# Sharing of the transposed-adjacency copies between the scalar and vector engines, epilogue step schedule of the first attention layer, and the score limit that selects the second layer's path

A Trainium2 kernel in raw Bass, reviewed for correctness before it was run.

## The reference

~~~python
import numpy as np
import jax
import jax.numpy as jnp
def _softmax(x, axis=-1):
    return jax.nn.softmax(x, axis=axis)
def _gelu(x):
    return jax.nn.gelu(x, approximate=True)
def _silu(x):
    return jax.nn.silu(x)
def _sigmoid(x):
    return jax.nn.sigmoid(x)
def _layernorm(x, axis=-1, eps=1e-05):
    m = jnp.mean(x, axis=axis, keepdims=True)
    v = jnp.var(x, axis=axis, keepdims=True)
    return (x - m) / jnp.sqrt(v + eps)
def _scatter_add(tgt, idx, src, axis=0):
    return tgt.at[idx].add(src)
def _segment_sum(src, seg, n):
    return jax.ops.segment_sum(src, seg, n)
kernel_name = 'mk_adj_preln_d2_adj_r2_79a6ce'
def setup_inputs(seed: int=0):
    np.random.seed(seed)
    _w = jnp.asarray
    def _rec_inputs():
        import jax
        import jax.numpy as jnp
        _gk = jax.random.key(seed)
        x = -0.000929 + 1 * jax.random.normal(jax.random.fold_in(_gk, 1), (4096, 128), jnp.float32)
        _w = (1.0 + jnp.arange(4096, dtype=jnp.float32)) ** (-0.5)
        _w = _w / _w.mean()
        _pij = jnp.clip(0.000488281 * _w[:, None] * _w[None, :], 0.0, 1.0)
        _a = jax.random.uniform(jax.random.fold_in(_gk, 2), (4096, 4096)) < _pij
        _af = _a.astype(jnp.float32)
        adj = _af
        return (x, adj)
    x, adj = _rec_inputs()
    def _L0_gnn_setup():
        import jax, jax.numpy as jnp
        import numpy as np
        N_BLOCKS = 16
        BLOCK = 256
        N = N_BLOCKS * BLOCK
        E = 128
        LAYER_NUM = 2
        NEG = -9000000000000000.0
        def _build_adj():
            filter_num = [BLOCK] * N_BLOCKS
            adj = np.zeros((N, N), dtype=np.float32)
            row = last = filter_num[0]
            for num in filter_num:
                adj[row:row + num, row - last:row] = 1.0
                row += num
                last = num
            np.fill_diagonal(adj, 0.0)
            return adj
        def _gat_layer(h, adj, W, b):
            n, e = h.shape
            att = jnp.matmul(h, h.T) / jnp.sqrt(jnp.asarray(e, h.dtype))
            A = jnp.where(adj > 0, att, jnp.asarray(NEG, h.dtype))
            A = jax.nn.softmax(A, axis=1)
            d = jnp.arange(n)
            A = A * 0.5
            A = A.at[d, d].add(0.5)
            nf1 = jnp.sum(adj[:, 0] != 0)
            mask = d < nf1
            A = jnp.where(mask[:, None], 0.0, A)
            A = A.at[d, d].set(jnp.where(mask, 1.0, A[d, d]))
            h_new = jnp.matmul(h, W.T) + b
            return jax.nn.relu(jnp.matmul(A, h_new))
        key = jax.random.key(seed)
        k_h, k_w0, k_w1 = jax.random.split(key, 3)
        h = jax.random.normal(k_h, (N, E), dtype=jnp.float32)
        adj = jnp.asarray(_build_adj())
        s = 1.0 / np.sqrt(E)
        W0 = jax.random.normal(k_w0, (E, E), dtype=jnp.float32) * s
        b0 = jnp.zeros((E,), dtype=jnp.float32)
        W1 = jax.random.normal(k_w1, (E, E), dtype=jnp.float32) * s
        b1 = jnp.zeros((E,), dtype=jnp.float32)
        return {'h': h, 'adj': adj, 'W0': W0, 'b0': b0, 'W1': W1, 'b1': b1}
    _L0_gnn_all = _L0_gnn_setup()
    _L0_gnn_in = {k: v for k, v in _L0_gnn_all.items() if k in ('W0', 'b0', 'W1', 'b1')}
    del _L0_gnn_all
    def _L1_gnn_setup():
        import jax, jax.numpy as jnp
        import numpy as np
        N = 4096
        D_IN = 128
        D_OUT = 128
        key = jax.random.key(seed)
        k1, k2, k3, k4 = jax.random.split(key, 4)
        x = jax.random.normal(k1, (N, D_IN), dtype=jnp.float32)
        adj = jax.random.uniform(k2, (N, N), dtype=jnp.float32)
        W = jax.random.normal(k3, (D_OUT, D_IN), dtype=jnp.float32) * (1.0 / np.sqrt(D_IN))
        b = jax.random.normal(k4, (D_OUT,), dtype=jnp.float32) * 0.01
        return {'x': x, 'adj': adj, 'W': W, 'b': b}
    _L1_gnn_all = _L1_gnn_setup()
    _L1_gnn_in = {k: v for k, v in _L1_gnn_all.items() if k in ('W', 'b')}
    del _L1_gnn_all
    return {'x': x, 'adj': adj, 'L0_gnn_W0': _L0_gnn_in['W0'], 'L0_gnn_b0': _L0_gnn_in['b0'], 'L0_gnn_W1': _L0_gnn_in['W1'], 'L0_gnn_b1': _L0_gnn_in['b1'], 'L1_gnn_W': _L1_gnn_in['W'], 'L1_gnn_b': _L1_gnn_in['b']}
def reference(x, adj, L0_gnn_W0, L0_gnn_b0, L0_gnn_W1, L0_gnn_b1, L1_gnn_W, L1_gnn_b):
    import jax
    import jax.numpy as jnp
    def _L0_gnn_ref(h, adj, W0, b0, W1, b1):
        import jax, jax.numpy as jnp
        import numpy as np
        N_BLOCKS = 16
        BLOCK = 256
        N = N_BLOCKS * BLOCK
        E = 128
        LAYER_NUM = 2
        NEG = -9000000000000000.0
        def _build_adj():
            filter_num = [BLOCK] * N_BLOCKS
            adj = np.zeros((N, N), dtype=np.float32)
            row = last = filter_num[0]
            for num in filter_num:
                adj[row:row + num, row - last:row] = 1.0
                row += num
                last = num
            np.fill_diagonal(adj, 0.0)
            return adj
        def _gat_layer(h, adj, W, b):
            n, e = h.shape
            att = jnp.matmul(h, h.T) / jnp.sqrt(jnp.asarray(e, h.dtype))
            A = jnp.where(adj > 0, att, jnp.asarray(NEG, h.dtype))
            A = jax.nn.softmax(A, axis=1)
            d = jnp.arange(n)
            A = A * 0.5
            A = A.at[d, d].add(0.5)
            nf1 = jnp.sum(adj[:, 0] != 0)
            mask = d < nf1
            A = jnp.where(mask[:, None], 0.0, A)
            A = A.at[d, d].set(jnp.where(mask, 1.0, A[d, d]))
            h_new = jnp.matmul(h, W.T) + b
            return jax.nn.relu(jnp.matmul(A, h_new))
        x = _gat_layer(h, adj, W0, b0)
        x = _gat_layer(x, adj, W1, b1)
        return x
    def _L1_gnn_ref(x, adj, W, b):
        import jax, jax.numpy as jnp
        import numpy as np
        N = 4096
        D_IN = 128
        D_OUT = 128
        a_hat = adj + jnp.eye(adj.shape[0], dtype=adj.dtype)
        d_inv_sqrt = jnp.sum(a_hat, axis=1) ** (-0.5)
        a_norm = a_hat * d_inv_sqrt[:, None] * d_inv_sqrt[None, :]
        out = a_norm @ x
        out = out @ W.T + b
        return out
    h = jnp.maximum(_layernorm(x, axis=-1), 0.0)
    x = x + _L0_gnn_ref(h, adj, L0_gnn_W0, L0_gnn_b0, L0_gnn_W1, L0_gnn_b1)
    h = jnp.maximum(_layernorm(x, axis=-1), 0.0)
    x = x + _L1_gnn_ref(h, adj, L1_gnn_W, L1_gnn_b)
    return x
_drawn_inputs = setup_inputs
def setup_inputs(seed=0):
    import zlib
    import numpy as np
    out = dict(_drawn_inputs(seed))
    spreads = {'L0_gnn_b0': (0.0, 0.1), 'L0_gnn_b1': (0.0, 0.1)}
    factors = {'L1_gnn_b': 6.759}
    for name, (base, spread) in spreads.items():
        noise = np.random.default_rng([zlib.crc32(name.encode()), seed]).standard_normal(out[name].shape)
        drawn = base * np.exp(spread * noise) if base else spread * noise
        out[name] = jnp.asarray(drawn.astype(out[name].dtype))
    for name, factor in factors.items():
        out[name] = (out[name] * factor).astype(out[name].dtype)
    return out
~~~

## The kernel before

This version passed the check below.

Parts that the change does not touch are left out, as marked.

~~~python
from contextlib import ExitStack
import concourse.bass as bass
from concourse import mybir
ALU = mybir.AluOpType
ACT = mybir.ActivationFunctionType
AX_X = mybir.AxisListType.X
F32 = mybir.dt.float32
F32R = mybir.dt.float32r
BF16 = mybir.dt.bfloat16
U8 = mybir.dt.uint8
U16 = mybir.dt.uint16
I32 = mybir.dt.int32
P = 128
EPS_LN = 1e-5
TINY = 2.0 ** -100
SAFE_SCORE = -1.0
def build(nc, x, adj, W0, b0, W1, b1, Wg, bg, out):
    N, E = x.shape
    assert E == P
    BW = 512
    NB = N // BW
    NJ = N // P
    UNITS = NJ // 2
    RT = BW // P
    CW = 512
    CPR = N // CW
    CHUNKS = RT * CPR
    PAIRS = 2
    AHEAD = 4
    SCALE = float(E) ** -0.5
    INV = 4
    EPI = INV + 4
    SLOTS = 4
    assert CHUNKS == 2 * UNITS and UNITS % PAIRS == 0 and NB % 2 == 0
    h1T_dram = nc.dram_tensor("h1T_scratch", [P, N], F32, kind="Internal").ap()
    x1_dram = nc.dram_tensor("x1_scratch", [N, E], F32, kind="Internal").ap()
    with ExitStack() as ctx:
        base = -(-nc.sbuf_base // 32) * 32
        at = {"next": base}
        SIZE = {F32: 4, F32R: 4, BF16: 2, U8: 1, U16: 2, I32: 4}
        def place(name, shape, dt, offset=None):
            n = SIZE[dt]
# ... lines 43 to 45 left out
            if offset is None:
                offset = at["next"]
                at["next"] += n
            return nc.alloc_sbuf_tensor_at(name, list(shape), dt, offset=offset), offset, offset + n
        adjT, adjT_at, _ = place("adjT", [P, NB, NJ, BW], U8)
        high, high_at, _ = place("high", [P, N], F32R)
# ... lines 52 to 112 left out
        def bank(name, shape):
            return ctx.enter_context(nc.psum_tensor(name, shape, F32))
# ... lines 115 to 117 left out
        pT = ctx.enter_context(nc.psum_tensor("pT", [P, 4, 2, P], BF16))
        def sem(name):
            return ctx.enter_context(nc.semaphore(name))
# ... lines 121 to 131 left out
        chunk_turned, chunk_summed = sem("chunk_turned"), sem("chunk_summed")
        kept_by_act, kept_by_dve = sem("kept_by_act"), sem("kept_by_dve")
        scores_ready = [sem(f"scores_ready{k}") for k in range(2)]
        exp_ready = [sem(f"exp_ready{k}") for k in range(2)]
# ... lines 136 to 164 left out
        def is_int(v):
            return isinstance(v, int)
        def wait(eng, s, value):
            if is_int(value):
                if value > 0:
                    eng.wait_ge(s, value)
            else:
                eng.wait_ge(s, value)
        def over_blocks(eng, body):
            body(0, 0, False, True)
            body(1, 1, True, True)
            with eng.Fori(1, NB // 2 - 1) as turn:
                body(turn * 2, 0, True, True)
                body(turn * 2 + 1, 1, True, True)
            body(NB - 2, 0, True, True)
            body(NB - 1, 1, True, False)
        def turned_unit(b, u, has_next):
            if u + AHEAD < UNITS:
                return b, u + AHEAD
            return (b + 1, u + AHEAD - UNITS) if has_next else None
        def one_by_one(eng, body):
            body(0, True)
            with eng.Fori(1, NB - 1) as b:
                body(b, True)
            body(NB - 1, False)
        def second_attention(eng, plain, guarded):
            eng.wait_ge(range_known, 1)
            safe = eng.value_load(all_safe[0:1, 0:1], min_val=0, max_val=1)
            with eng.If(safe == 1):
                plain()
            with eng.Else():
                guarded()
            eng.end_ifs()
        def kept_place(b, u):
            q, it = u // 2, 2 * (u % 2)
            if is_int(b):
                return adjT[:, b, 4 * q:4 * q + 4, it * P:(it + 2) * P]
            return adjT[:, bass.ds(b, 1), 4 * q:4 * q + 4, it * P:(it + 2) * P].rearrange("p a t i -> p (a t) i")
        turned = pT[:, :, :, :].rearrange("p t c i -> p t (c i)")
        def adj_unit(b, u):
            if is_int(b):
                return adjT[:, b, 2 * u:2 * u + 2, :]
            return adjT[:, bass.ds(b, 1), 2 * u:2 * u + 2, :].rearrange("p a t i -> p (a t) i")
        def adj_tile(b, t):
            if is_int(b):
                return adjT[:, b, t, :]
            return adjT[:, bass.ds(b, 1), t, :].rearrange("p a i -> p (a i)")
        def widened_by_act(b, t):
            return t % 2 == 1 and not (is_int(b) and b == 0)
        def widened_before(b, t):
            if is_int(b) and b == 0:
                return 0, t
            return b * (NJ // 2) - NJ // 2 + t // 2, b * (NJ // 2) + NJ // 2 + (t + 1) // 2
        def over_pairs(eng, body):
            for par in range(2):
                body(par, par)
            with eng.Fori(1, NB // 2) as turn:
                for par in range(2):
                    body(turn * 2 + par, par)
        GROUPS = NJ // 4
        LN = 4
        LT = NJ // LN
        def group_bank(grp):
            return pS[:, (grp // 2) % 2, grp % 2, :]
        def feat_bank(L, grp):
            return pAcc[:, grp % 2, :] if L == 0 else group_bank(grp)
        PROJECT, FINISH = 7, 12
        BATCH = ((0, (NB - 1) * RT), ((NB - 1) * RT, NB * RT))
# ... lines 233 to 235 left out
        def _(sp):
            def load_unit(b, u):
                q, it = u // 2, 2 * (u % 2)
                if u >= PAIRS or not is_int(b):
                    wait(sp, chunk_turned, b * UNITS + u - PAIRS + 1)
                    wait(sp, chunk_summed, b * UNITS + u - PAIRS + 1)
                rows = adj[bass.ds(b * BW + it * P, 2 * P), q * CW:(q + 1) * CW]
                sp.dma_start(chunk[:, u % PAIRS, :, :], rows.rearrange("(c p) j -> p c j", p=P))\
# ... lines 244 to 258 left out
            def load_x(b):
                wait(sp, x1_stored, b * 16)
                wait(sp, stats_made, b)
                sp.dma_start(x_block[:, :, :], x[bass.ds(b * BW, BW), :].rearrange("(t p) d -> p t d", p=P))\
                    .then_inc(x_block_loaded, 16)
# ... lines 264 to 292 left out
        def _(pool):
# ... lines 294 to 301 left out
            def add_self_loops(b):
                pool.wait_ge(prob_ready[1], (b + 1) * UNITS)
                wait(pool, self_loops, b)
                diags = [adjT[:, b, b * RT + t, t * P:(t + 1) * P] for t in range(RT)]
                for t in range(RT):
# ... lines 307 to 319 left out
            def guarded():
                for b in range(NB):
                    wait(pool, shifted, b * UNITS)
                    wait(pool, epi_step[1], b * EPI)
                    pool.wait_ge(row_max_step, (b + 1) * UNITS * 2)
                    nc.gpsimd.partition_all_reduce(max_all[:, :], row_max[:, :], P, bass.bass_isa.ReduceOp.max)\
# ... lines 326 to 336 left out
        def _(act):
# ... lines 338 to 345 left out
            act.dma_start(bg_all[:, :], bg.rearrange("(a d) -> a d", a=1).broadcast_to([P, P])).then_inc(bias_loaded, 16)
            def keep_unit(b, u):
                act.wait_ge(chunk_turned, b * UNITS + u + 1)
                nc.scalar.activation(kept_place(b, u), turned, ACT.Copy).then_inc(kept_by_act, 1)
            def sum_unit(b, u):
                act.wait_ge(chunk_loaded[u % PAIRS], 16 * (b * (UNITS // PAIRS) + u // PAIRS + 1))
                wait(act, chunk_summed, b * UNITS + u)
                for c in range(2):
                    last = nc.scalar.activation(junk[:, c, :], chunk[:, u % PAIRS, c, :], ACT.Copy,
# ... lines 355 to 367 left out
                nc.scalar.activation(high[:, grp * BW:(grp + 1) * BW], group_bank(grp), ACT.Relu).then_inc(high_ready, 1)
            sum_unit(0, 0)
            keep_unit(0, 0)
            x_root(0)
            act.wait_ge(w_turned, 3)
            for k in range(2):
                nc.scalar.activation(WT_high[:, k, :], pMisc[:, k * P:(k + 1) * P], ACT.Copy).then_inc(w_high_ready, 1)
            nc.scalar.activation(WgT[:, :], pMisc[:, 3 * P:4 * P], ACT.Copy).then_inc(w_high_ready, 1)
            x_root(1)
            high_of_x(0)
            high_of_x(1)
            x_root(2)
            high_of_x(2)
            high_of_x(3)
            x_root(3)
            feat_copy(0, 0)
            feat_copy(0, 1)
            high_of_x(4)
            high_of_x(5)
            feat_copy(0, 2)
            feat_copy(0, 3)
            high_of_x(6)
            high_of_x(7)
            sum_unit(0, 1)
            for grp in range(4, GROUPS):
                feat_copy(0, grp)
            sum_unit(0, 2)
            keep_unit(0, 2)
            sum_unit(0, 3)
            def epi_own(L, b):
                act.wait_ge(own_made[L], b + 1)
                wait(act, epi_step[L], b * EPI)
                nc.scalar.activation(tB[:, :], pMisc[:, :], ACT.Copy).then_inc(own_kept[L], 1)
            def epi_relu(L, b):
                act.wait_ge(epi_step[L], b * EPI + EPI)
                nc.scalar.activation(tC[:, :], tA[:, :], ACT.Relu, bias=bias_col[:, L:L + 1]).then_inc(relu_done[L], 1)
                if L == 0:
                    act.wait_ge(relu_done[L], b + 1)
                    if not (is_int(b) and b == NB - 1):
                        act.dma_start(h1T_dram[:, bass.ds(b * BW, BW)], tC[:, :]).then_inc(stored, 16)
                    nc.scalar.activation(tA[:, :], tC[:, :], ACT.Square).then_inc(square_ready, 1)
            def attention(L):
                def body(b, par, has_prev, has_next):
                    for u in range(UNITS):
                        g = b * UNITS + u
                        act.wait_ge(scores_ready[L], g + 1)
                        if not (is_int(b) and b == 0 and u < 2):
                            wait(act, prob_used[L], g - 1)
                            wait(act, prob_added[L], g - 1)
                        nc.scalar.activation(prob[:, u % 2, :, :], pS[:, u % 2, :, :], ACT.Exp,
                                             scale=SCALE).then_inc(exp_ready[L], 1)
                        ahead = turned_unit(b, u, has_next)
                        if L == 0 and ahead:
                            if u % 2 == 0:
                                keep_unit(*ahead)
                            sum_unit(*ahead)
                        if has_prev and u == 1:
                            epi_own(L, b - 1)
                        if has_prev and u == 11:
                            epi_relu(L, b - 1)
                        if not has_next and u == UNITS - 1:
                            epi_own(L, b)
                over_blocks(act, body)
            act.wait_ge(bias_loaded, 48)
            attention(0)
            def high_of_h1(grp):
                if grp < GROUPS - 1:
                    act.wait_ge(h1_loaded[grp % 4], 16 * (grp // 4 + 1))
                    src = chunk[:, (grp // 2) % 2, grp % 2, :]
                else:
                    act.wait_ge(relu_done[0], NB)
                    src = tC[:, :]
                nc.scalar.activation(high[:, grp * BW:(grp + 1) * BW], src, ACT.Copy).then_inc(high_ready, 1)
            act.wait_ge(own_made[0], NB)
            act.wait_ge(scores_ready[0], NB * UNITS)
            high_of_h1(0)
            high_of_h1(1)
            act.wait_ge(prob_used[0], NB * UNITS)
            feat_copy(1, 0)
            for grp in range(2, 5):
# ... lines 448 to 472 left out
            def rows_and_high(grp):
                act.wait_ge(x1_loaded[grp], 16)
                act.wait_ge(scale_ready, 1 if grp < NB - 1 else 2)
                if grp >= 2:
                    act.wait_ge(z_low_ready, grp - 1)
# ... lines 478 to 491 left out
            def keep_agg(b, par):
                act.wait_ge(adj_used, (b + 1) * NJ)
                wait(act, res_made, b)
                nc.scalar.activation(aggT[:, :], pAcc[:, par, :], ACT.Copy).then_inc(agg_kept, 1)
            roots(0)
# ... lines 497 to 501 left out
            def body(b, par):
                if is_int(b) and b == 0:
                    for grp in range(2, GROUPS):
                        rows_and_high(grp)
                        if grp == 3:
                            roots(1)
                    return
                for t in range(NJ):
                    if widened_by_act(b, t):
# ... lines 511 to 516 left out
        def _(dve):
            def keep_unit(b, u):
                dve.wait_ge(chunk_turned, b * UNITS + u + 1)
                nc.vector.tensor_copy(kept_place(b, u), turned).then_inc(kept_by_dve, 1)
            dve.wait_ge(consts_ready, 4)
            nc.vector.tensor_copy(ident_bf[:, :], ident[:, :]).then_inc(ident_ready, 1)
# ... lines 523 to 543 left out
                                                   ALU.subtract, ALU.mult)
                last.then_inc(h_ready, 1)
            def low_of_x(grp):
                cols = slice(grp * BW, (grp + 1) * BW)
                dve.wait_ge(high_ready, grp + 1)
                nc.vector.scalar_tensor_tensor(out=low[:, cols], in0=group_bank(grp), scalar=0.0,
                                               in1=high[:, cols].bitcast(F32), op0=ALU.max,
                                               op1=ALU.subtract).then_inc(low_ready, 1)
            x_variances(0)
            x_variances(1)
            x_normal(0)
            for k in range(2):
                dve.wait_ge(w_high_ready, 3)
                nc.vector.tensor_tensor(WT_low[:, k, :], pMisc[:, k * P:(k + 1) * P],
                                        WT_high[:, k, :].bitcast(F32), ALU.subtract).then_inc(w_low_ready, 1)
            x_normal(1)
            x_variances(2)
            low_of_x(0)
            low_of_x(1)
            x_normal(2)
            x_variances(3)
            low_of_x(2)
            low_of_x(3)
            x_normal(3)
            for grp in range(4, GROUPS):
                low_of_x(grp)
            keep_unit(0, 1)
            dve.wait_ge(col0_loaded, 16)
            nc.vector.tensor_scalar(col0_set[:, :], col0[:, :], 0.0, None, ALU.not_equal).then_inc(col0_step, 1)
            dve.wait_ge(col0_step, 1)
            nc.vector.tensor_reduce(col0_sum[:, :], col0_set[:, :], AX_X, ALU.add).then_inc(col0_counted, 1)
            dve.wait_ge(consts_ready, 4)
            nc.vector.tensor_copy(first_row_f[:, :], first_row[:, :]).then_inc(col0_step, 1)
            dve.wait_ge(col0_step, 2)
            dve.wait_ge(col0_total, 1)
            nc.vector.tensor_scalar(left_in_block[:, :], first_row_f[:, :], -1.0, pMisc[:, 2 * P:2 * P + 1],
                                    ALU.mult, ALU.add).then_inc(rows_ready, 1)
            dve.wait_ge(rows_ready, 1)
            keep_unit(0, 3)
            def epilogue(L, b, par, step):
                s = epi_step[L]
                if step < INV:
                    if step == 0:
                        dve.wait_ge(den_made[L], b + 1)
                        if L == 0:
                            wait(dve, stored, b * 16)
                            wait(dve, square_ready, b)
                        else:
                            wait(dve, turned_back, b)
                    cols = slice(step * BW // INV, (step + 1) * BW // INV)
                    nc.vector.reciprocal(tC[:, cols], pMisc[:, cols]).then_inc(s, 1)
                elif step == INV:
                    dve.wait_ge(s, b * EPI + INV)
                    dve.wait_ge(prob_used[L], b * UNITS + UNITS)
                    if is_int(b) and b == 0:
                        dve.wait_ge(tiny_ready, L + 1)
                    nc.vector.scalar_tensor_tensor(out=tA[:, :], in0=pAcc[:, par, :], scalar=tiny_sum[:, L:L + 1],
                                                   in1=tC[:, :], op0=ALU.add, op1=ALU.mult).then_inc(s, 1)
                elif step == INV + 1:
                    dve.wait_ge(s, b * EPI + INV + 1)
                    dve.wait_ge(own_kept[L], b + 1)
                    nc.vector.tensor_tensor(tA[:, :], tA[:, :], tB[:, :], ALU.subtract).then_inc(s, 1)
                elif step == INV + 2:
                    dve.wait_ge(s, b * EPI + INV + 2)
                    left = left_in_block[:, b:b + 1] if is_int(b) else left_in_block[:, bass.ds(b, 1)]
                    nc.vector.scalar_tensor_tensor(out=tA[:, :], in0=row_in_block[:, :], scalar=left, in1=tA[:, :],
                                                   op0=ALU.is_ge, op1=ALU.mult).then_inc(s, 1)
                elif step == INV + 3:
                    dve.wait_ge(s, b * EPI + INV + 3)
                    nc.vector.scalar_tensor_tensor(out=tA[:, :], in0=tA[:, :], scalar=0.5, in1=tB[:, :],
                                                   op0=ALU.mult, op1=ALU.add).then_inc(s, 1)
            def steps_at(L, u):
                if L == 1:
                    return range(u - 3, u - 2) if 3 <= u < 3 + EPI else ()
                return range(u - 4, u - 2) if u % 2 == 0 and 4 <= u < 4 + EPI else ()
            def epi_norm(b):
                dve.wait_ge(norm_made, b + 1)
                dst = norm_max[:, b:b + 1] if is_int(b) else norm_max[:, bass.ds(b, 1)]
                nc.vector.tensor_reduce(dst, pMisc[:, :], AX_X, ALU.max).then_inc(norm_read, 1)
            def tiny(L):
                dve.wait_ge(feat_summed, L + 1)
                nc.vector.tensor_scalar(tiny_sum[:, L:L + 1], pMisc[:, 0:1], TINY, None, ALU.mult).then_inc(tiny_ready, 1)
            def residual(b):
                dve.wait_ge(turned_back, b + 1)
                dve.wait_ge(x_block_loaded, 16 * (b + 1))
                nc.vector.tensor_tensor(x_block[:, :, :], x_block[:, :, :],
                                        pMisc[:, :].rearrange("p (t d) -> p t d", t=RT), ALU.add).then_inc(x1_made, 1)
            def statistics(b):
                dve.wait_ge(x1_made, b + 1)
                for t in range(RT):
                    last = nc.vector.bn_stats(stats2[:, t, :], x_block[:, t, :])
                last.then_inc(stats_made, 1)
                dve.wait_ge(stats_made, b + 1)
                nc.vector.tensor_copy(stats_all[:, bass.ds(b * RT, RT), :], stats2[:, :, :]).then_inc(stats_kept, 1)
            def means(blocks):
                dve.wait_ge(stats_kept, blocks[-1] + 1)
                for b in blocks:
                    for t in range(RT * b, RT * (b + 1)):
                        last = nc.vector.bn_aggr(mean_var2[:, t, :], stats_all[:, t, :])
                    last.then_inc(mean_var_kept, 1)
            def attention(L):
                def body(b, par, has_prev, has_next):
                    for u in range(UNITS):
                        if L == 0 and u % 2 == 0:
                            dve.wait_ge(kept_by_act, b * (UNITS // 2) + u // 2 + 1)
                            dve.wait_ge(kept_by_dve, b * (UNITS // 2) + u // 2 + 1)
                        g = b * UNITS + u
                        pr = prob[:, u % 2, :, :]
                        a = adj_unit(b, u)
                        dve.wait_ge(exp_ready[L], g + 1)
                        nc.vector.tensor_tensor(pr, pr, a, ALU.mult).then_inc(prob_ready[L], 1)
                        ahead = turned_unit(b, u, has_next)
                        if L == 0 and ahead and u % 2 == 1:
                            keep_unit(*ahead)
                        add_unit(L, b, u)
                        if not has_prev and u == 10:
                            tiny(L)
                        if has_prev:
                            for step in steps_at(L, u):
                                epilogue(L, b - 1, 1 - par, step)
                        if has_prev and u == 14 and L == 0:
                            epi_norm(b - 1)
                        if has_prev and u == 13 and L == 1:
                            residual(b - 1)
                        if has_prev and u == 14 and L == 1:
                            statistics(b - 1)
                        if L == 1 and not has_next and u in (2, 3):
                            means(range(3 * u - 6, 3 * u - 3))
                        if L == 1 and not has_next and u == 15:
                            means(range(NB - 2, NB - 1))
                    keep_sum(L, b)
                over_blocks(dve, body)
            def add_unit(L, b, u):
                g = b * UNITS + u
                pr = prob[:, u % 2, :, :]
                dve.wait_ge(prob_ready[L], g + 1)
                if u == 0:
                    wait(dve, sum_kept[L], b)
                    nc.vector.tensor_scalar(psumR[:, :], pr[:, 0, :], (N // P) * TINY, None,
                                            ALU.add).then_inc(half_added[L], 1)
                else:
                    dve.wait_ge(prob_added[L], g)
                    nc.vector.tensor_tensor(psumR[:, :], psumR[:, :], pr[:, 0, :], ALU.add).then_inc(half_added[L], 1)
                dve.wait_ge(half_added[L], g + 1)
                nc.vector.tensor_tensor(psumR[:, :], psumR[:, :], pr[:, 1, :], ALU.add).then_inc(prob_added[L], 1)
            def keep_sum(L, b):
                dve.wait_ge(prob_added[L], b * UNITS + UNITS)
                if L == 0:
                    wait(dve, norm_made, b)
                else:
                    wait(dve, relu_done[L], b)
                nc.vector.tensor_copy(tA[:, :], psumR[:, :]).then_inc(sum_kept[L], 1)
            def guarded():
                def body(b, has_next):
                    if is_int(b) and b == 0:
                        tiny(1)
                    else:
                        dve.wait_ge(relu_done[1], b)
                        dve.wait_ge(prob_used[1], b * UNITS)
                    for u in range(UNITS):
                        g = b * UNITS + u
                        dve.wait_ge(scan_scores, g + 1)
                        wait(dve, row_max_step, 2 * g)
                        nc.vector.tensor_tensor(scan[:, :, :], pS[:, u % 2, :, :], adj_unit(b, u),
                                                ALU.mult).then_inc(masked, 1)
                        dve.wait_ge(masked, g + 1)
                        if u == 0:
                            wait(dve, max_spread, b)
                            nc.vector.tensor_copy(row_max[:, :], scan[:, 0, :]).then_inc(row_max_step, 1)
                        else:
                            nc.vector.tensor_tensor(row_max[:, :], row_max[:, :], scan[:, 0, :],
                                                    ALU.max).then_inc(row_max_step, 1)
# ... lines 716 to 720 left out
                    for u in range(UNITS):
                        g = b * UNITS + u
                        pr = prob[:, u % 2, :, :]
                        dve.wait_ge(scores_ready[1], g + 1)
                        if not (is_int(b) and b == 0 and u < 2):
                            dve.wait_ge(prob_used[1], g - 1)
                            dve.wait_ge(prob_added[1], g - 1)
# ... lines 728 to 736 left out
                    if has_next:
                        for step in range(EPI):
                            epilogue(1, b, 1, step)
                        residual(b)
                        statistics(b)
                    else:
                        means(range(NB - 1))
                one_by_one(dve, body)
            attention(0)
            def low_of_h1(grp):
                cols = slice(grp * BW, (grp + 1) * BW)
                src = chunk[:, (grp // 2) % 2, grp % 2, :] if grp < GROUPS - 1 else tC[:, :]
                dve.wait_ge(high_ready, GROUPS + grp + 1)
                nc.vector.tensor_tensor(low[:, cols], src, high[:, cols].bitcast(F32), ALU.subtract).then_inc(low_ready, 1)
            low_of_h1(0)
            low_of_h1(1)
            for step in range(EPI):
                epilogue(0, NB - 1, 1, step)
                if step in (1, 3, 5):
# ... lines 756 to 760 left out
            dve.wait_ge(largest_known, 1)
            nc.vector.tensor_scalar(all_safe[:, :], largest[:, :], SAFE_SCORE / SCALE, None,
                                    ALU.is_le).then_inc(range_known, 1)
            for grp in range(6, GROUPS):
# ... lines 765 to 795 left out
            def widen(b, t):
                if t < 2:
                    dve.wait_ge(self_loops, b + 1)
                if not (is_int(b) and b == 0 and t < SLOTS):
                    dve.wait_ge(adj_used, b * NJ + t - SLOTS + 1)
                nc.vector.tensor_copy(adj_wide[:, t % SLOTS, :], adj_tile(b, t)).then_inc(wide_by_dve, 1)
# ... lines 802 to 804 left out
            for t in range(SLOTS):
                widen(0, t)
            for step in range(EPI):
                epilogue(1, NB - 1, 1, step)
                if step in (1, INV + 1):
                    low_of_z((step - 1) // INV)
            def body(b, par):
                first = is_int(b) and b == 0
                for t in range(NJ):
                    if first and t % 4 == 0 and t >= 8:
                        low_of_z(t // 4)
                    if not widened_by_act(b, t) and not (first and t < SLOTS):
                        widen(b, t)
                    if first and t == 6:
                        residual(NB - 1)
                        statistics(NB - 1)
                        means(range(NB - 1, NB))
                        variances(1)
                    if first and t == 15:
                        scales(1)
                    if t == FINISH and not first:
                        finish(b - 1, 1 - par)
            def finish(b, par):
                dve.wait_ge(res_made, b + 1)
                dve.wait_ge(x1_biased, NB)
                if not (is_int(b) and b < 2):
                    dve.wait_ge(res_stored[par], (b - par) * 8)
                for t in range(RT):
                    row = b * RT + t
                    last = nc.vector.scalar_tensor_tensor(
                        out=res[:, par, t, :], in0=pMisc[:, t * P:(t + 1) * P], scalar=scal2[:, 2, bass.ds(row, 1)],
                        in1=x1[:, bass.ds(row, 1), :].rearrange("p a d -> p (a d)"), op0=ALU.mult, op1=ALU.add)
                last.then_inc(res_ready, 1)
            over_pairs(dve, body)
            finish(NB - 1, 1)
        @block.tensor
        def _(pe):
            pe.wait_ge(consts_ready, 4)
            def turn_unit(b, u):
                pe.wait_ge(chunk_loaded[u % PAIRS], 16 * (b * (UNITS // PAIRS) + u // PAIRS + 1))
                if u % 2:
                    pe.wait_ge(kept_by_act, b * (UNITS // 2) + u // 2 + 1)
                else:
                    wait(pe, kept_by_dve, b * (UNITS // 2) + u // 2)
                for c in range(2):
                    upper = chunk[:, u % PAIRS, c, :].bitcast(BF16).rearrange("p (j two) -> p j two", two=2)[:, :, 1]
                    for m in range(4):
                        mm = nc.tensor.transpose(pT[:, m, c, :], upper[:, m * P:(m + 1) * P], ident_bf[:, :])
                mm.then_inc(chunk_turned, 1)
            def product3(dst, a_high, a_low, b_high, b_low):
                nc.tensor.matmul(dst, a_high, b_high, start=True, stop=False)
                nc.tensor.matmul(dst, a_high, b_low, start=False, stop=False)
                return nc.tensor.matmul(dst, a_low, b_high, start=False, stop=True)
            def make_feat(L, grp):
                pe.wait_ge(low_ready, L * GROUPS + grp + 1)
                ring = 2 if L == 0 else 4
                if grp >= ring:
                    pe.wait_ge(feat_ready, L * GROUPS + grp - ring + 1)
                for t in range(4 * grp, 4 * grp + 4):
                    mm = product3(feat_bank(L, grp)[:, (t % 4) * P:(t % 4 + 1) * P],
                                  high[:, t * P:(t + 1) * P], low[:, t * P:(t + 1) * P],
                                  WT_high[:, L, :], WT_low[:, L, :])
                mm.then_inc(feat_made, 1)
            def sum_feat(L):
                if L == 0:
                    pe.wait_ge(rows_ready, 1)
                for t in range(NJ):
                    mm = nc.tensor.matmul(pMisc[:, 0:1], feat[:, t, :], ones[:, 0:1],
                                          start=(t == 0), stop=(t == NJ - 1))
                mm.then_inc(feat_summed, 1)
# ... lines 875 to 906 left out
            def unit_scores(b, u):
                rows = bass.ds(b * BW, BW)
                for h in range(2):
                    t = 2 * u + h
                    mm = product3(pS[:, u % 2, h, :], high[:, t * P:(t + 1) * P], low[:, t * P:(t + 1) * P],
                                  high[:, rows], low[:, rows])
                return mm
            def scores(L, b, u):
                if not (is_int(b) and b == 0 and u < 2):
                    pe.wait_ge(exp_ready[L], b * UNITS + u - 1)
                unit_scores(b, u).then_inc(scores_ready[L], 1)
            def own(L, b):
                if L == 0:
                    wait(pe, norm_read, b)
                else:
                    wait(pe, x1_made, b)
                if is_int(b) and b == 0:
                    pe.wait_ge(tiny_ready, L + 1)
# ... lines 925 to 945 left out
            def attention(L):
                def body(b, par, has_prev, has_next):
                    for u in range(UNITS):
                        ahead = turned_unit(b, u, has_next)
                        if L == 0 and ahead:
                            turn_unit(*ahead)
                        if L == 1 and not has_prev and u == 0:
                            pe.wait_ge(feat_ready, 2 * GROUPS)
                        if u < UNITS - 1:
                            scores(L, b, u + 1)
                        elif has_next:
                            scores(L, b + 1, 0)
                        if not has_prev and u == 8:
                            sum_feat(L)
                        if has_prev and u == 1:
# ... lines 961 to 963 left out
                        if has_prev and u == 12:
                            norms(b - 1) if L == 0 else turn_back(b - 1)
                        if not has_next and u == 14:
                            own(L, b)
                        if u == 0 and not (is_int(b) and b < 2):
                            pe.wait_ge(epi_step[L], (b - 1) * EPI)
                        mix(L, b, par, u)
                scores(L, 0, 0)
                over_blocks(pe, body)
            def guarded():
                def body(b, has_next):
# ... lines 975 to 977 left out
                    for u in range(UNITS):
                        g = b * UNITS + u
                        if u < 2:
                            wait(pe, shifted, b * UNITS)
                        else:
                            pe.wait_ge(row_max_step, 2 * g - 2)
                        unit_scores(b, u).then_inc(scan_scores, 1)
                    pe.wait_ge(max_spread, b + 1)
                    for u in range(UNITS):
# ... lines 987 to 989 left out
                        if u >= 1:
                            if u == 1:
                                wait(pe, epi_step[1], b * EPI)
                            mix(1, b, 1, u - 1)
                    mix(1, b, 1, UNITS - 1)
# ... lines 995 to 1011 left out
            def body(b, par):
                for t in range(NJ):
                    by_act, by_dve = widened_before(b, t)
                    if widened_by_act(b, t):
                        pe.wait_ge(wide_by_act, by_act + 1)
                    else:
                        pe.wait_ge(wide_by_dve, by_dve + 1)
                    if is_int(b) and b == 0 and t % 4 == 0:
                        pe.wait_ge(z_low_ready, t // 4 + 1)
                    if t == 0 and not (is_int(b) and b < 2):
                        pe.wait_ge(agg_kept, b - 1)
                    nc.tensor.matmul(pAcc[:, par, :], z_high[:, t, :], adj_wide[:, t % SLOTS, :], start=(t == 0), stop=False)
                    nc.tensor.matmul(pAcc[:, par, :], z_low[:, t, :], adj_wide[:, t % SLOTS, :], start=False,
                                     stop=(t == NJ - 1)).then_inc(adj_used, 1)
                    if is_int(b) and b == 0 and t == 3:
                        turn_back(NB - 1)
                    if t == PROJECT and not (is_int(b) and b == 0):
                        project(b - 1)
            def project(b):
                pe.wait_ge(agg_kept, b + 1)
                wait(pe, res_ready, b)
                pe.wait_ge(x1_made, NB)
                for t in range(RT):
# ... lines 1035 to 1039 left out
_INS = ['x', 'adj', 'L0_gnn_W0', 'L0_gnn_b0', 'L0_gnn_W1', 'L0_gnn_b1', 'L1_gnn_W', 'L1_gnn_b']
_OUTS = [((4096, 128), 'float32')]
def kernel(**inputs):
# ... lines 1043 to 1048 left out
    for name in _INS:
        a = _np.ascontiguousarray(inputs[name])
        arrays[f"in_{name}_dram"] = a
        args.append(nc.dram_tensor(f"in_{name}_dram", a.shape, _mybir.dt.from_np(a.dtype), kind="ExternalInput").ap())
    for i, (shape, dtype) in enumerate(_OUTS):
        dt = _mybir.dt.from_np(_np.dtype(dtype))
        args.append(nc.dram_tensor(f"out_{i}_dram", shape, dt, kind="ExternalOutput").ap())
    build(nc, *args)
    r = _run(nc, [arrays], core_ids=[0])
    return r.results[0]["out_0_dram"]
~~~

## The change

The change takes work off the vector engine during the first attention layer. The scalar engine now copies three of every four transposed adjacency units out of PSUM and the vector engine copies the fourth, with a helper `kept_before` giving both semaphore counts to the waiters. The layer-0 epilogue steps are spread over units 4 to 10 so that they fall beside the units where the vector engine has no copy to make. `SAFE_SCORE` becomes 60, so the second layer runs its direct exponential whenever the largest possible score is small enough.

~~~diff
--- before.py
+++ after.py
@@ -12,9 +12,9 @@
 I32 = mybir.dt.int32
 P = 128
 EPS_LN = 1e-5
 TINY = 2.0 ** -100
-SAFE_SCORE = -1.0
+SAFE_SCORE = 60.0
 def build(nc, x, adj, W0, b0, W1, b1, Wg, bg, out):
     N, E = x.shape
     assert E == P
     BW = 512
@@ -194,8 +194,12 @@
                 plain()
             with eng.Else():
                 guarded()
             eng.end_ifs()
+        def kept_by_vector(u):
+            return u % 4 == 3
+        def kept_before(b, u):
+            return b * (3 * UNITS // 4) + 3 * (u // 4) + u % 4, b * (UNITS // 4) + u // 4
         def kept_place(b, u):
             q, it = u // 2, 2 * (u % 2)
             if is_int(b):
                 return adjT[:, b, 4 * q:4 * q + 4, it * P:(it + 2) * P]
@@ -390,8 +394,9 @@
             high_of_x(7)
             sum_unit(0, 1)
             for grp in range(4, GROUPS):
                 feat_copy(0, grp)
+            keep_unit(0, 1)
             sum_unit(0, 2)
             keep_unit(0, 2)
             sum_unit(0, 3)
             def epi_own(L, b):
@@ -417,9 +422,9 @@
                         nc.scalar.activation(prob[:, u % 2, :, :], pS[:, u % 2, :, :], ACT.Exp,
                                              scale=SCALE).then_inc(exp_ready[L], 1)
                         ahead = turned_unit(b, u, has_next)
                         if L == 0 and ahead:
-                            if u % 2 == 0:
+                            if not kept_by_vector(ahead[1]):
                                 keep_unit(*ahead)
                             sum_unit(*ahead)
                         if has_prev and u == 1:
                             epi_own(L, b - 1)
@@ -566,9 +571,8 @@
             low_of_x(3)
             x_normal(3)
             for grp in range(4, GROUPS):
                 low_of_x(grp)
-            keep_unit(0, 1)
             dve.wait_ge(col0_loaded, 16)
             nc.vector.tensor_scalar(col0_set[:, :], col0[:, :], 0.0, None, ALU.not_equal).then_inc(col0_step, 1)
             dve.wait_ge(col0_step, 1)
             nc.vector.tensor_reduce(col0_sum[:, :], col0_set[:, :], AX_X, ALU.add).then_inc(col0_counted, 1)
@@ -614,9 +618,9 @@
                                                    op0=ALU.mult, op1=ALU.add).then_inc(s, 1)
             def steps_at(L, u):
                 if L == 1:
                     return range(u - 3, u - 2) if 3 <= u < 3 + EPI else ()
-                return range(u - 4, u - 2) if u % 2 == 0 and 4 <= u < 4 + EPI else ()
+                return {4: (0,), 5: (1,), 6: (2, 3), 8: (4, 5), 9: (6,), 10: (7,)}.get(u, ())
             def epi_norm(b):
                 dve.wait_ge(norm_made, b + 1)
                 dst = norm_max[:, b:b + 1] if is_int(b) else norm_max[:, bass.ds(b, 1)]
                 nc.vector.tensor_reduce(dst, pMisc[:, :], AX_X, ALU.max).then_inc(norm_read, 1)
@@ -644,17 +648,18 @@
             def attention(L):
                 def body(b, par, has_prev, has_next):
                     for u in range(UNITS):
                         if L == 0 and u % 2 == 0:
-                            dve.wait_ge(kept_by_act, b * (UNITS // 2) + u // 2 + 1)
-                            dve.wait_ge(kept_by_dve, b * (UNITS // 2) + u // 2 + 1)
+                            by_act, by_dve = kept_before(b, u + 2)
+                            dve.wait_ge(kept_by_act, by_act)
+                            wait(dve, kept_by_dve, by_dve)
                         g = b * UNITS + u
                         pr = prob[:, u % 2, :, :]
                         a = adj_unit(b, u)
                         dve.wait_ge(exp_ready[L], g + 1)
                         nc.vector.tensor_tensor(pr, pr, a, ALU.mult).then_inc(prob_ready[L], 1)
                         ahead = turned_unit(b, u, has_next)
-                        if L == 0 and ahead and u % 2 == 1:
+                        if L == 0 and ahead and kept_by_vector(ahead[1]):
                             keep_unit(*ahead)
                         add_unit(L, b, u)
                         if not has_prev and u == 10:
                             tiny(L)
@@ -841,12 +846,13 @@
         def _(pe):
             pe.wait_ge(consts_ready, 4)
             def turn_unit(b, u):
                 pe.wait_ge(chunk_loaded[u % PAIRS], 16 * (b * (UNITS // PAIRS) + u // PAIRS + 1))
-                if u % 2:
-                    pe.wait_ge(kept_by_act, b * (UNITS // 2) + u // 2 + 1)
+                by_act, by_dve = kept_before(b, u)
+                if u % 4:
+                    pe.wait_ge(kept_by_act, by_act)
                 else:
-                    wait(pe, kept_by_dve, b * (UNITS // 2) + u // 2)
+                    wait(pe, kept_by_dve, by_dve)
                 for c in range(2):
                     upper = chunk[:, u % PAIRS, c, :].bitcast(BF16).rearrange("p (j two) -> p j two", two=2)[:, :, 1]
                     for m in range(4):
                         mm = nc.tensor.transpose(pT[:, m, c, :], upper[:, m * P:(m + 1) * P], ident_bf[:, :])
~~~

## The check

The check is the build for the chip, then a run in the instruction-level simulator with its race detector on. The run must end, and the outputs must be finite and agree with the reference within bounds. The ways it can end:

A. it passes
B. a data race: two accesses to the same memory (SBUF, PSUM or DRAM) that nothing orders, a PSUM bank conflict among them
C. a semaphore race: a wait that different increments can meet, or an increment or clear that is not ordered with a wait and can change what the wait sees
D. deadlock or hang: instructions wait on each other for ever, whether the build finds the cycle, the simulator stops, or the run times out
E. NaN or inf turns up in an output or on the way
F. wrong values: finite, but they differ from the reference by more than the check allows
G. a read of memory that was never written or still holds another tile's data, or an access out of bounds
H. the build refuses the kernel: no space, an operand or instruction that the hardware rules do not allow, or a check of the builder such as low-precision accumulation
I. the chip stops the program with an error

## The review, before the run

Sizes: N=4096, NB=8, NJ=32, UNITS=16, AHEAD=4, PAIRS=2.

**`pT`, one PSUM bank, written by PE and read by ACT or DVE.**
- The reader waits `chunk_turned >= b*UNITS+u+1`. The next `turn_unit` must wait for the copy of unit u-1.
- For u%4 in 1..3 that copy is ACT's. `kept_before` gives `12b + 3*(u//4) + u%4`, exactly the ACT copies before u. For u=7 this is 3+3=6, namely units 0,1,2,4,5,6.
- For u%4==0 the previous unit has u%4==3, so it is DVE's, and the count is `4b + u//4`. At (1,0) that is 4, namely units 3,7,11,15.
- At (0,0) the count is 0 and the helper `wait` skips it. Each semaphore has one incrementing engine, so no other increment can meet a wait.

**Who keeps what.** `ahead[1]` is u+4 or u-12, so it is congruent to u mod 4. ACT tests `not kept_by_vector(ahead[1])` and DVE tests `kept_by_vector(ahead[1])`, so every unit has one owner. The prologue agrees: ACT keeps units 0,1,2 and DVE keeps unit 3. Totals are 96 and 32.

**`adjT` read by DVE.** `adj_unit(b,u)` covers tiles 2u and 2u+1, written by keep units 2*(u//2) and 2*(u//2)+1. The wait at even u uses `kept_before(b, u+2)`. At u=0 it asks for 2 ACT and 0 DVE copies; at u=2, 3 and 1; at u=14, 12b+12 and 4b+4. All are exact. Layer 1 reads follow on the same engine, after it has waited for everything.

**Deadlock in the loop.**
- PE trip u turns unit u+4 and needs unit u+3 kept. That copy sits in trip u-1 of ACT or DVE, after the exp or the mask product, and needs only the turn PE issued at the start of its own trip u-1.
- With `has_next` false, `ahead` is None for u>=12 on all three engines.

**Deadlock in the prologue.**
- ACT's `keep_unit(0, 1)` now follows `feat_copy(0, 7)`. PE's `turn_unit(0, 2)` waits for it.
- This would lock only if PE turned unit 2 before `make_feat(0, 7)`. The PE prologue is not shown.
- The old DVE copy came after every `low_of_x`, so an early turn there would already have stalled the projections. That order is improbable.
- DVE's `keep_unit(0, 3)` still follows the column count.

**Epilogue schedule.** The map issues steps 0..7 once each, in order, at u=4,5,6,6,8,8,9,10. ACT's `epi_relu` at u=11 waits `b*EPI+EPI`. Each dependent step keeps its own `dve.wait_ge(s, ...)`. PE's next write of `pMisc` is `norms` at u=12, after relu and square, so the later reciprocal at u=5 meets no writer.

**Score limit.**
- At -1.0 the guarded path always ran, since a maximum squared norm cannot be negative. At 60 the threshold is 60·sqrt(128)≈679, while squared norms of h1 should be some tens, so `plain` runs.
- h1 is a ReLU output, so scores are non-negative, exponentials are at least 1 and of order e^6 at most, and `N*TINY` does not disturb them.
- Plain layer 1 was followed through: steps at u=3..10, residual at 13, statistics at 14, means of blocks 0–6 by the end of the last block, `own` of block 7 at u=14. Final `par` is 1 and the counts match guarded, so the shared tail fits either branch.
- `scores(1,0,0)` overwrites banks that `feat_copy(1,4)` and `feat_copy(1,5)` read. The wait covering this must lie in code not shown; the visible `feat_ready` wait at u=0 comes after it.

**Build.** `kept_place` with `it=2` on ACT has the same shape and dtype as before. Multiplying the loop register by 12 is new, since the earlier factors were powers of two, but it is ordinary register arithmetic.

Least trusted: the PE prologue order around `turn_unit(0, 2)`, then the plain path that the previous version did not execute.

Chances: A 82%, B 5%, C 1%, D 6%, E 1%, F 2%, G 1%, H 2%, I 0%.

Forecast: A

## The result

The version passed the check.

## Which parts matter

Each of these was run through the same check:

- the change without its part at lines 16 to 16 (from `SAFE_SCORE = -1.0`) of the kernel before: passed the check
- the change without its part at lines 648 to 649 (from `dve.wait_ge(kept_by_act, b * (UNITS // 2) + u // 2 + 1)`) of the kernel before: deadlocked ("DeadlockException: Deadlock detected! / simulate(): machine quiescent with 13 timeline(s) still parked — deadlock: /   core 0 I-126: parked on SemWait { wait: SyncWait { sync_type: semaphore, id: 132, ant_name: Some("chunk_turned"), wait_mode: sem_ge_imm, wait_value: Some(8), wait_reg: None }, receive_overhead_ns: 0 }")
- the change without its part at lines 656 to 848 (from `if L == 0 and ahead and u % 2 == 1:`) of the kernel before: deadlocked ("DeadlockException: Deadlock detected! / simulate(): machine quiescent with 23 timeline(s) still parked — deadlock: /   core 0 I-111: parked on SemWait { wait: SyncWait { sync_type: semaphore, id: 132, ant_name: Some("chunk_turned"), wait_mode: sem_ge_imm, wait_value: Some(3), wait_reg: None }, receive_overhead_ns: 0 }")

## Why

The full version passed. Three partial versions were run, and two of them bear on the main question, which is whether the new split and every count derived from it agree.

**One bank, two copiers.** `pT` is written by PE and emptied by ACT or DVE. PE may turn unit u only after unit u-1 has been copied out. `kept_before(b, u)` returns `12b + 3*(u//4) + u%4` for ACT and `4b + u//4` for DVE, since UNITS is 16.
- For u=2 in block 0, PE takes the branch `if u % 4:` and waits for 2 ACT copies, units 0 and 1.
- For u=4 it waits for 1 DVE copy, unit 3.
- ACT tests `not kept_by_vector(ahead[1])` and DVE tests `kept_by_vector(ahead[1])` on the same unit, so their answers are complementary and each unit is copied once.

**Run with the old DVE owner test and old PE waits (lines 656 to 848).** It deadlocked with `chunk_turned` awaited at 3.
- In `turn_unit(0, 2)`, the old line waits for `kept_by_dve` at 0*8 + 2//2 = 1, before the transposes.
- `keep_unit(0, 1)` has moved to ACT, so DVE's first copy is `keep_unit(0, 3)`, which first waits for `chunk_turned >= 4`.
- PE raises `chunk_turned` to 3 and then 4 only after that wait. PE therefore waits for DVE, and DVE waits for PE.
- ACT's `keep_unit(0, 2)` and SP's `load_unit(0, 4)` both wait for the value 3, which agrees with the message.

**Run with the old DVE waits (lines 648 to 649).** It deadlocked with `chunk_turned` awaited at 8.
- In block 0 at u=2, the old wait asks for `kept_by_dve >= 2`. Only unit 3 has been copied by DVE.
- DVE's next copy, unit 7, stands in its own trip u=3, after the wait. DVE waits for itself.
- DVE and ACT cannot be the ones waiting for 8 there. By the code the value fits SP's `load_unit(0, 9)`, though the message names no engine.

The new wait, `kept_before(b, u + 2)`, asks at u=2 for 3 ACT copies and 1 DVE copy. Those are units 0 to 3; `adj_unit(0, 2)` and `adj_unit(0, 3)` read tiles 4 to 7, which units 2 and 3 write.

**The moved copy.** ACT now runs `keep_unit(0, 1)` after `feat_copy(0, 7)`. Had PE placed `turn_unit(0, 2)` before `make_feat(0, 7)`, ACT would have waited for PE's projection and PE for ACT's copy. The pass shows that this order does not occur. A version with ACT's copy in another place was not run.

**Epilogue steps.** The map issues steps 0 to 7 once each, in order, and still ends at u=10. ACT's `epi_relu` at u=11 waits for `b * EPI + EPI`. Each dependent step keeps its wait on `s`. A dropped step would leave that count one short; this was not run.

**Score limit.** The version with `SAFE_SCORE = -1.0` also passed, so this part is not needed for passing.
- At -1.0 the threshold is negative, and a maximum squared norm is not, so the guarded path should run.
- At 60 the threshold is about 679 for the squared norm, and the scaled score is at most 60. Then e^60 is about 1.1e26, and 4096 such terms give about 4.7e29, below the fp32 limit of 3.4e38.
- h1 is a ReLU output, so scores are not negative and no exponential vanishes.

No run prints `all_safe`. That the plain path ran is an estimate from the size of h1. The evidence also does not show that the new split is faster.

## On a chip

The pass says nothing of whether moving copies to the scalar engine saves time on a chip; nothing shown measures it. The exponential there comes from a table with measured errors of up to 165 ULP in [1,2), by the Trainium skill's page "ScalarE: Activation LUTs", and nothing shown says whether the simulator models that error.

## The review in hindsight

The forecast was right. The deciding step was counting `kept_before` unit by unit against the owner of each copy: "Each semaphore has one incrementing engine, so no other increment can meet a wait" and "All are exact". The two deadlocked runs confirm that these counts carry the change, since restoring either set of old waits stops the kernel in block 0 or its prologue.

The place it trusted least, `turn_unit(0, 2)` in the PE prologue, is where the run with lines 656 to 848 restored blocks by the code. In the full version the order there was sound; it depended on lines left out, and "That order is improbable" was a fair limit to state.

The bound of e^6 for the exponentials was an estimate. The threshold alone already bounds them by e^60, which is finite in fp32 and would have closed the overflow question without guessing the data.

## What to carry to other kernels

When work is moved from one engine to another, recount every wait on the semaphores of both, for the consumer, for the producer that reuses the buffer, and for the prologue, with real unit numbers. Two runs here deadlocked because one set of waits kept the old share while copies that it counted had moved to the other engine. Look especially for an engine that waits for an increment it makes itself later in its own program order. When a constant selects a branch at run time, review the newly selected branch as new code.
